# A change to a kernel

A Trainium2 kernel in raw Bass. Each change is traced through the code before it is run; then its result is given, and at the end why.

## The inputs

From the reference program:

~~~python
kernel_name = 'mk_xattn_ffn_d1_seqx_r4_72a2ea'
~~~

The reference program's inputs, by name, type and shape:

~~~text
x: float32 [32, 128, 256]
ctx_1024: float32 [32, 128, 256]
L0_xattn_igate_kernel: float32 [768, 4]
L0_xattn_igate_bias: float32 [4]
L0_xattn_fgate_kernel: float32 [768, 4]
L0_xattn_fgate_bias: float32 [4]
L0_xattn_outnorm_scale: float32 [256]
L0_ffn_router_w: float32 [8, 256]
L0_ffn_w1: float32 [8, 256, 1024]
L0_ffn_w2: float32 [8, 1024, 256]
~~~

## The kernel

This version passes the check below. Parts that the changes do not touch are left out, as marked.

~~~python
from contextlib import ExitStack
import numpy as np
import concourse.bass as bass
from concourse import mybir
ALU = mybir.AluOpType
ACT = mybir.ActivationFunctionType
AX = mybir.AxisListType
F32, F16, BF16, I32 = mybir.dt.float32, mybir.dt.float16, mybir.dt.bfloat16, mybir.dt.int32
P = 128
NB, S, D = 32, 128, 256
NH, DH = 4, 64
NE, HID = 8, 1024
G = 4
NG = NB // G
NT = NB * S
CK = D // P
MK = HID // P
R = G * NH
FG = 32
PARTS = 3
KP = 32 * (PARTS - 1) + 32
ROW = D + 4
# ... lines 23 to 26 left out
WSCALE = 16.0
W1, W2 = CK * HID, MK * D
EPS = 1e-5
# ... lines 30 to 32 left out
C_EBASE = C_W8 + NE
# ... lines 34 to 45 left out
def after(eng, sem, value):
    if isinstance(value, int) and value <= 0:
        return
    eng.wait_ge(sem, value)
def apart(eng, sem):
    eng.sem_inc(sem, 1)
def build(nc, x, ctx_in, ig_k, ig_b, fg_k, fg_b, gamma, router_w, w1, w2, cf, cb, pad_rows, out):
    with ExitStack() as stack:
# ... lines 54 to 61 left out
        cst = sb("cst", [P, C_F32])
# ... lines 63 to 70 left out
        gate_b = sb("gate_b", [FG + R, 1])
# ... lines 72 to 75 left out
        xt = [sb(f"xt{p}", [P, G, D]) for p in range(2)]
        vt = [sb(f"vt{p}", [P, G, NH, DH + 1]) for p in range(2)]
        xn = sb("xn", [P, G, D])
        st1 = sb("st1", [P, G, 6])
        mv1 = sb("mv1", [P, G, 2])
# ... lines 81 to 88 left out
        gmn = sb("gmn", [R, P])
        gcs = sb("gcs", [R, P])
        gi = sb("gi", [R, P])
# ... lines 92 to 98 left out
        en = [sb(f"en{p}", [P, R]) for p in range(2)]
# ... lines 100 to 102 left out
        ss = sb("ss", [P, R])
        n0 = sb("n0", [P, R])
        n1 = sb("n1", [P, R])
        n2 = sb("n2", [P, R])
        hv = sb("hv", [P, R])
# ... lines 108 to 114 left out
        sq = xn2[:, :, :].rearrange("p b (h d) -> p (b h) d", h=NH)
        ctn = [sb(f"ctn{p}", [P, G, D]) for p in range(2)]
        rT = sb("rT", [P, G, CK, P])
        rowb = [sb(f"rowb{p}", [P, G, ROW]) for p in range(2)]
        lg = sb("lg", [P, G, NE])
        lg2 = sb("lg2", [P, G, NE])
        eq = sb("eq", [P, G, NE])
        key = sb("key", [P, G, NE])
        m1 = sb("m1", [P, G])
        m2 = sb("m2", [P, G])
        km1 = sb("km1", [P, G])
        km2 = sb("km2", [P, G])
        oh1 = sb("oh1", [P, G, NE])
        oh2 = sb("oh2", [P, G, NE])
        msk = sb("msk", [P, G, NE], F16)
        cum = sb("cum", [P, NE], F16)
        csum = sb("csum", [P, NE])
        sf = sb("sf", [P, 2, G])
        d21 = sb("d21", [P, G])
        e21 = sb("e21", [P, G])
        den = sb("den", [P, G])
        c1 = sb("c1", [P, G])
        c2 = sb("c2", [P, G])
        rb = sb("rb", [P, G, NE])
        a1 = sb("a1", [P, G, NE])
        a2 = sb("a2", [P, G, NE])
        slot = [sb(f"slot{p}", [P, 2, G], I32) for p in range(2)]
        tok = sb("tok", [P, G])
        wcv = [sb(f"wcv{p}", [P, 2 * (W1 + W2)], F16) for p in range(2)]
        wring = sb("wring", [P, RING, 2 * (W1 + W2)], F16)
        wst = [wring[:, p, :].bitcast(F32) for p in range(2)]
# ... lines 146 to 170 left out
        T0, T1, KE, KO, DE, DO, UB, SF = bank
        TB, KB, DB = [T0, T1], [KE, KO], [DE, DO]
        LG, RK = DE[:, 0:G * NE], DO[:, 0:G * NE]
# ... lines 174 to 179 left out
        s_x = [sem(f"x_loaded{p}") for p in range(2)]
# ... lines 181 to 184 left out
        s_bn1 = sem("x_stats")
        s_mv1 = sem("x_mean_var")
        s_ve1 = sem("x_var_eps")
        s_rs1 = sem("x_rstd")
        s_xn = sem("x_normed")
        s_tq = sem("qk_transposed")
        s_qk = sem("qk_copied")
# ... lines 192 to 194 left out
        s_ga = sem("gate_abs")
        s_ge = sem("gate_exp")
        s_gl = sem("gate_log")
        s_gmn = sem("gate_min")
        s_gcs = sem("gate_cumsum")
        s_gi = sem("gate_input")
# ... lines 201 to 203 left out
        s_pt = sem("gate_parts")
# ... lines 205 to 207 left out
        s_en = sem("neg_logd_exp")
# ... lines 209 to 213 left out
        s_u = sem("pv_copied")
        s_sq = sem("pv_squared")
        s_ss = sem("pv_sumsq")
        s_n = sem("normaliser_steps")
        s_hrs = sem("head_rstd")
# ... lines 219 to 222 left out
        s_bn2 = sem("x1_stats")
        s_mv2 = sem("x1_mean_var")
        s_ve2 = sem("x1_var_eps")
        s_rs2 = sem("x1_rstd")
# ... lines 227 to 230 left out
        s_rTc = sem("x1n_T_copied")
        s_lg = sem("logits_ready")
        s_lgc = sem("logits_copied")
        s_rk = sem("router_steps")
        s_km = sem("top_two_steps")
        s_sl = sem("slot_steps")
        s_sf = sem("slot_sums")
        s_cu = sem("count_steps")
        s_mt = sem("meta_steps")
        s_msk = sem("expert_masks")
        s_e21 = sem("router_exp")
        s_rank = sem("ranks_ready")
        s_slot = sem("slots_ready")
        s_meta = sem("row_meta")
        s_sc = [sem(f"rows_scattered{p}") for p in range(2)]
        s_w16 = sem("second_weights_scaled")
# ... lines 247 to 270 left out
        s_apart = {n: sem(f"waits_apart_{n}") for n in ("sp", "pe", "dve", "pool")}
        N_CST = 16 * (7 + 2 * G)
        N_PREP = 7
        def groups(eng, step):
# ... lines 275 to 286 stand in the diff
            with eng.Fori(1, TILES // RING - 1) as it:
                for i in range(RING):
                    tile(RING * it + i, i, it)
# ... lines 290 to 293 left out
        def _(sp):
            gk_i = ig_k.rearrange("(c p) h -> p c h", p=P)
            gk_f = fg_k.rearrange("(c p) h -> p c h", p=P)
            sp.dma_start(xt[0][:, :, :], x[0:G].rearrange("b p d -> p b d")).then_inc(s_x[0], 16)
            sp.dma_start(cst[:, :], cf).then_inc(s_cst, 16)
            sp.dma_start(gate_w[:, :, 0, :], gk_i).then_inc(s_cst, 16)
            sp.dma_start(gate_w[:, :, 1, :], gk_f).then_inc(s_cst, 16)
            for b in range(G):
                sp.dma_start(gate_b[NH * b:NH * b + NH, :], ig_b.rearrange("(h o) -> h o", o=1)).then_inc(s_cst, 16)
                sp.dma_start(gate_b[FG + NH * b:FG + NH * b + NH, :], fg_b.rearrange("(h o) -> h o", o=1)).then_inc(s_cst, 16)
# ... lines 304 to 319 left out
            def load_w(g, p, q):
# ... lines 321 to 324 left out
                sp.dma_start(wst[p][:, W1:W1 + W2].rearrange("p (m n) -> p m n", m=MK),
                             w2[bass.ds(g, 1)].rearrange("o (m p) n -> p (o m) n", p=P)).then_inc(s_wst[p], 16)
            def copy_x(g, p, q):
                sp.wait_ge(s_x[p], 16 * (q + 1))
                apart(sp, s_apart["sp"])
                after(sp, s_xn2, G * (g - 1))
                after(sp, s_x1o[p], 16 * q)
                sp.dma_start(x1[p][:, :, :], xt[p][:, :, :]).then_inc(s_xc[p], 16)
            def store_x1(g, p, q):
                sp.wait_ge(s_x1, g + 1)
                sp.dma_start(out[bass.ds(g * G * P, G * P), :].rearrange("(b p) d -> p b d", p=P),
                             x1[p][:, :, :]).then_inc(s_x1o[p], 16)
            def store_w(g, p, q):
# ... lines 338 to 344 stand in the diff
                if t:
                    load_w(*t)
                    copy_x(*t)
                if m:
                    store_w(*m)
                    store_x1(*m)
# ... lines 351 to 354 left out
            groups(sp, step)
            sp.wait_ge(s_tab, 1)
            for p in range(2):
                sp.wait_ge(s_sc[p], 16 * 2 * G * NG // 2)
                sp.wait_ge(s_wo[p], 16 * NG // 2)
# ... lines 360 to 377 left out
        def _(pe):
            pe.wait_ge(s_cst, N_CST)
            for c in range(CK):
                mm = pe.transpose(SF[:, c * NE:(c + 1) * NE], rw[:, c * P:(c + 1) * P], ident[0:NE, 0:NE])
            mm.then_inc(s_rwt, 1)
            pe.wait_ge(s_rwc, 1)
            pe.wait_ge(s_prep, N_PREP + 1)
            pe.wait_ge(s_prepg, 3)
            def turn(g, p, q, b):
# ... lines 387 to 393 stand in the diff
                    pe.transpose(TB[b % 2][:, j * P:(j + 1) * P], xn[:, b, j * P:(j + 1) * P], ident)
                for j in range(CK):
                    mm = pe.transpose(TB[b % 2][:, (CK + j) * P:(CK + j + 1) * P],
                                      ctn[p][:, b, j * P:(j + 1) * P], ident)
                mm.then_inc(s_tq, 1)
            def gates(g, p, q, b):
                pe.wait_ge(s_qk, G * g + b + 1)
                if b == 0:
                    after(pe, s_en, g)
                for j in range(2 * CK):
                    mm = pe.matmul(SF[0:FG + R, 0:P], gate_wb[:, j, b, :], qkT[p][:, b, j, :],
                                   start=(b == 0 and j == 0), stop=(b == G - 1 and j == 2 * CK - 1))
                mm.then_inc(s_gt, 1)
            def neg_logd_turn(g, p, q):
                pe.wait_ge(s_gnm, g + 1)
                after(pe, s_en, g)
                apart(pe, s_apart["pe"])
                pe.transpose(SF[:, 3 * P:3 * P + R], gnm[:, :], ident[0:R, 0:R]).then_inc(s_nT, 1)
            def logd(g, p, q, h):
# ... lines 413 to 429 left out
            def scores(g, p, q, h):
                after(pe, s_ct, 2 * (2 * g + h))
                for b2 in range(2):
                    b = 2 * h + b2
                    for hp in range(2):
                        for par in range(2):
                            rows_ = slice(DH * par, DH * par + DH)
                            o = KB[par][:, (2 * b2 + hp) * P:(2 * b2 + hp + 1) * P]
                            mm = pe.matmul(o, qkT[p][rows_, b, CK + hp, :], qkT[p][rows_, b, hp, :],
                                           start=True, stop=True)
                mm.then_inc(s_kq, 1)
            def values(g, p, q, b):
                pe.wait_ge(s_ct, 2 * (2 * g + b // 2 + 1))
                pe.wait_ge(s_vc, g + 1)
                after(pe, s_u, G * g + b)
                after(pe, s_sq, G * g + b)
                for h4 in range(NH):
                    c0 = (2 * (b % 2) + h4 // 2) * P
                    mm = pe.matmul(UB[:, h4 * (DH + 1):(h4 + 1) * (DH + 1)],
                                   ct[b // 2][:, h4 % 2, c0:c0 + P], vt[p][:, b, h4, :],
                                   start=True, stop=True)
# ... lines 451 to 457 stand in the diff
                                          xn2[:, 2 * h + b2, j * P:(j + 1) * P], ident)
                mm.then_inc(s_rt, 1)
            def logits(g, p, q):
                after(pe, s_dt, 4 * (min(g + 2, NG) if isinstance(g, int) else g + 2) - 1)
                for b in range(G):
                    pe.wait_ge(s_rTc, 2 * g + b // 2 + 1)
                    for j in range(CK):
                        mm = pe.matmul(LG[:, b * NE:(b + 1) * NE], rT[:, b, j, :], rwT[:, j, :],
                                       start=(j == 0), stop=(j == CK - 1))
                mm.then_inc(s_lg, 1)
            def ranks(g, p, q):
                pe.wait_ge(s_msk, g + 1)
                after(pe, s_dt, 4 * (min(g + 2, NG) if isinstance(g, int) else g + 2))
                after(pe, s_cu, 2 * g)
                pe.matmul(RK, tri_h[:, :], msk[:, :, :], start=True, stop=False, skip_group_check=True)
                for n in range(1, G):
                    pe.matmul(RK[:, n * NE:], ones_h[:, :], msk[:, 0:G - n, :], start=False,
                              stop=False, skip_group_check=True)
                for b in range(G):
# ... lines 477 to 519 stand in the diff
            XP, YP, HPS = SF, [KE, KO, UB], [DE, DO]
            xp = XP[:, 0:CK * P].bitcast(F16)
            def turn(i, k, it):
                pe.wait_ge(s_xr[k], 16 * (it + 1))
                after(pe, s_xtc, i)
                xr = xrow[k][:, :].bitcast(F16)
                for j in range(2 * CK):
                    mm = pe.transpose(xp[:, j * P:(j + 1) * P], xr[:, j * P:(j + 1) * P], ident_h[:, :])
                mm.then_inc(s_xtp, 1)
# ... lines 529 to 569 left out
        def _(act):
            def turned(g, p, q, b):
                act.wait_ge(s_tq, G * g + b + 1)
                if b == 0:
                    after(act, s_kq, 2 * (g - 1))
                act.activation(qkT[p][:, b, :, :], TB[b % 2][:, :].rearrange("p (j n) -> p j n", j=2 * CK),
                               ACT.Copy).then_inc(s_qk, 1)
            def log_sigmoid(g, p, q):
                act.wait_ge(s_gt, G * (g + 1))
                after(act, s_gcs, g)
                act.activation(ga[:, :], SF[FG:FG + R, 0:P], ACT.Abs, bias=gate_b[FG:FG + R, :]).then_inc(s_ga, 1)
                act.wait_ge(s_ga, g + 1)
                act.activation(ge[:, :], ga[:, :], ACT.Exp, scale=-1.0).then_inc(s_ge, 1)
                act.wait_ge(s_ge, g + 1)
                act.activation(gl_[:, :], ge[:, :], ACT.Ln, bias=1.0).then_inc(s_gl, 1)
            def exp_neg_logd(g, p, q):
                act.wait_ge(s_nT, g + 1)
                after(act, s_n, 5 * (g - 1))
                act.activation(en[p][:, :], SF[:, 3 * P:3 * P + R], ACT.Exp).then_inc(s_en, 1)
            def decay(g, p, q, h):
                for par in range(2):
                    act.wait_ge(s_d, 2 * (2 * g + h) + par + 1)
                    after(act, s_ct, 2 * (2 * g + h - 2) + par + 1)
                    act.activation(dt_[h][:, par, :], DB[par][:, :], ACT.Exp).then_inc(s_dt, 1)
            def values(g, p, q, b):
                act.wait_ge(s_pv, G * g + b + 1)
                if b == 0:
                    after(act, s_tt, g)
                    after(act, s_n, 5 * g)
                    after(act, s_rt, 2 * g)
                    after(act, s_lo, g)
                    after(act, s_hi, g)
                hd = UB[:, 0:NH * (DH + 1)].rearrange("p (h d) -> p h d", h=NH)
                act.activation(u[:, NH * b:NH * (b + 1), :], hd, ACT.Copy).then_inc(s_u, 1)
                act.activation(sq[:, NH * b:NH * (b + 1), :], hd[:, :, 0:DH], ACT.Square).then_inc(s_sq, 1)
            def split_w1(g, p, q):
# ... lines 606 to 613 stand in the diff
                               ).then_inc(s_wh2, 1)
            def row_high(g, p, q):
                act.wait_ge(s_xn2, G * (g + 1))
                after(act, s_sc[p], 16 * 2 * G * q)
                act.activation(rowb[p][:, :, 0:D // 2].bitcast(F16), xn2[:, :, :], ACT.Copy).then_inc(s_hi, 1)
            def router_turned(g, p, q, h):
                act.wait_ge(s_rt, 2 * g + h + 1)
                if h == 0:
                    after(act, s_lg, g)
                act.activation(rT[:, 2 * h:2 * h + 2, :, :],
                               TB[h][:, :].rearrange("p (b j n) -> p b j n", b=2, j=CK),
                               ACT.Copy).then_inc(s_rTc, 1)
            def router_exp(g, p, q):
# ... lines 627 to 665 stand in the diff
            def gelu(i, a):
                act.wait_ge(s_h, 2 * i + a + 1)
                after(act, s_glo, 2 * i + a - 1)
                act.activation(gf[a], HPS[a][:, :], ACT.Gelu, scale=1.0 / WSCALE).then_inc(s_gf, 1)
                after(act, s_m2, 2 * i + a - 1)
                act.activation(gh[a][:, :, :], HPS[a][:, :].rearrange("p (m n) -> p m n", m=4), ACT.Gelu,
                               scale=1.0 / WSCALE).then_inc(s_gh, 1)
            def cross(i, k):
# ... lines 674 to 676 left out
                act.activation(yc[:, :], YP[k][:, D:2 * D], ACT.Copy, scale=cw[k][:, :]).then_inc(s_yc, 1)
# ... lines 678 to 687 left out
        def _(dve):
# ... lines 689 to 691 left out
            dve.memset(cum[:, :], 0.0).then_inc(s_prep, 1)
            dve.memset(gate_wb[:, :, :, :], 0.0).then_inc(s_prep, 1)
            dve.wait_ge(s_cst, N_CST)
            dve.tensor_tensor(gate_w[:, CK:2 * CK, :, :], gate_w[:, CK:2 * CK, :, :],
                              gate_w[:, 2 * CK:3 * CK, :, :], ALU.add).then_inc(s_prep, 1)
            dve.wait_ge(s_prep, N_PREP - 1)
            for b in range(G):
                for i in range(2):
                    cp = dve.tensor_copy(gate_wb[:, :, b, FG * i + NH * b:FG * i + NH * (b + 1)],
# ... lines 701 to 704 left out
            dve.tensor_copy(rwT[:, :, :], SF[:, 0:CK * NE].rearrange("p (c e) -> p c e", c=CK)).then_inc(s_rwc, 1)
            dve.wait_ge(s_prep, N_PREP)
# ... lines 707 to 723 stand in the diff
                for b in range(G):
                    dve.tensor_scalar(xn[:, b, :], xt[p][:, b, :], mv1[:, b, 0:1], rs1[:, b:b + 1],
                                      ALU.subtract, ALU.mult).then_inc(s_xn, 1)
            def ctx_means(g, p, q):
                dve.wait_ge(s_c[p], 16 * (q + 1))
                after(dve, s_vm, g)
                dve.reduce_sum(vsum[:, :], ctn[p][:, :, :].rearrange("p b (h d) -> p (b h) d", h=NH), AX.X
# ... lines 731 to 733 left out
                dve.tensor_scalar(vmean[:, :], vsum[:, :], 1.0 / DH, None, ALU.mult).then_inc(s_vm, 1)
            def scores(g, p, q, h):
                dve.wait_ge(s_kq, 2 * g + h + 1)
                after(dve, s_pv, G * (g - 1) + 2 * h + 2)
                for par in range(2):
                    dve.wait_ge(s_dt, 2 * (2 * g + h) + par + 1)
                    dve.scalar_tensor_tensor(ct[h][:, par, :], KB[par][:, :], DH ** -0.5, dt_[h][:, par, :],
                                             ALU.mult, ALU.mult).then_inc(s_ct, 1)
            def x1_stats(g, p, q):
                dve.wait_ge(s_x1, g + 1)
                for b in range(G):
                    after(dve, s_mv2, G * (g - 1) + b + 1)
                    dve.bn_stats(st2[:, b, :], x1[p][:, b, :]).then_inc(s_bn2, 1)
                after(dve, s_xn2, G * g)
                after(dve, s_ve2, g)
                for b in range(G):
                    dve.wait_ge(s_bn2, G * g + b + 1)
                    apart(dve, s_apart["dve"])
                    dve.bn_aggr(mv2[:, b, :], st2[:, b, :]).then_inc(s_mv2, 1)
            def x1_norm(g, p, q):
                dve.wait_ge(s_rs2, g + 1)
                after(dve, s_rt, 2 * g)
                after(dve, s_hi, g)
                after(dve, s_lo, g)
                for b in range(G):
                    dve.tensor_scalar(xn2[:, b, :], x1[p][:, b, :], mv2[:, b, 0:1], rs2[:, b:b + 1],
                                      ALU.subtract, ALU.mult).then_inc(s_xn2, 1)
            def split_w1(g, p, q):
# ... lines 762 to 876 stand in the diff
                dve.tensor_tensor_scan(gcs[:, :], gmn[:, :], gl_[:, :], 0.0, ALU.add, ALU.subtract).then_inc(s_gcs, 1)
                dve.wait_ge(s_gcs, g + 1)
                dve.wait_ge(s_gi, g + 1)
                dve.tensor_tensor(gm[:, 0, :], gi[:, :], gcs[:, :], ALU.add).then_inc(s_ng, 1)
                dve.wait_ge(s_ng, g + 1)
                dve.tensor_tensor_scan(gm[:, 1, :], gm[:, 0, :], gm[:, 0, :], 3e38, ALU.min, ALU.min).then_inc(s_gmx, 1)
# ... lines 883 to 888 stand in the diff
                dve.tensor_tensor(gr[:, :, :], gm[:, :, :], parts[p][0:R, :, :], ALU.subtract).then_inc(s_gr, 1)
                dve.wait_ge(s_gr, 3 * g + 1)
                dve.tensor_copy(parts[p][32:32 + R, :, :], gr[:, :, :]).then_inc(s_pt, 1)
                dve.tensor_copy(grb[:, :, :], gr[:, :, :]).then_inc(s_gr, 1)
                dve.wait_ge(s_gr, 3 * g + 2)
                dve.tensor_tensor(gr2[:, :, :], gr[:, :, :], grb[:, :, :], ALU.subtract).then_inc(s_gr, 1)
                dve.wait_ge(s_gr, 3 * g + 3)
                dve.tensor_copy(parts[p][64:64 + R, :, :], gr2[:, :, :]).then_inc(s_pt, 1)
                dve.wait_ge(s_pt, PARTS * (g + 1))
                dve.tensor_tensor(mblk[p][:, :, :], parts[p][:, 1:2, :].to_broadcast([KP, NH, P]),
                                  cbf[0:KP, B_HMASK:B_HMASK + NH].unsqueeze(2).to_broadcast([KP, NH, P]),
                                  ALU.mult).then_inc(s_mb, 1)
            def head_norm(g, p, q):
                dve.wait_ge(s_hrs, g + 1)
                dve.wait_ge(s_ss, g + 1)
                dve.tensor_tensor(sq, u[:, :, 0:DH], hrs[:, :].unsqueeze(2).to_broadcast([P, R, DH]),
                                  ALU.mult).then_inc(s_tt, 1)
# ... lines 906 to 934 stand in the diff
            dve.tensor_copy(tok[:, :], cst[:, C_TOK:C_TOK + G])
            dve.tensor_copy(ones_h[:, :], cbf[:, B_ONES:B_ONES + P]).then_inc(s_prep, 1)
            groups(dve, step)
            step = [0]
            def link(ins):
                step[0] += 1
                ins.then_inc(s_tb, 1)
                dve.wait_ge(s_tb, step[0])
            i_b = cst[:, C_TILE:C_TILE + TILES]
            dve.wait_ge(s_cnt, 1)
            dve.wait_ge(s_lo, NG)
            link(dve.tensor_copy(ncnt[:, :], T0[:, 0:NE]))
            link(dve.tensor_tensor(te3[:, :, :], ncnt[:, :].unsqueeze(2).to_broadcast([P, NE, NB]),
# ... lines 948 to 1003 left out
        def _(pool):
# ... lines 1005 to 1017 left out
            def centre(g, p, q):
                pool.wait_ge(s_vm, g + 1)
                pool.wait_ge(s_c[p], 16 * (q + 1))
                after(pool, s_pv, G * (g - 1))
                pool.tensor_tensor(vt[p][:, :, :, 0:DH].rearrange("p b h d -> p (b h) d"),
                                   ctn[p][:, :, :].rearrange("p b (h d) -> p (b h) d", h=NH),
                                   vmean[:, :].unsqueeze(2).to_broadcast([P, R, DH]),
                                   ALU.subtract).then_inc(s_vc, 1)
            def head_rstd(g, p, q):
                pool.wait_ge(s_n, 5 * g + 5)
                after(pool, s_tt, g)
                pool.tensor_tensor(hrs[:, :], hv[:, :], mhalf[:, :], ALU.pow).then_inc(s_hrs, 1)
            def residual(g, p, q):
                pool.wait_ge(s_tg, g + 1)
                pool.wait_ge(s_xc[p], 16 * (q + 1))
                pool.tensor_tensor(x1[p][:, :, :], x1[p][:, :, :], xn2[:, :, :], ALU.add).then_inc(s_x1, 1)
            def x1_rstd(g, p, q):
                pool.wait_ge(s_mv2, G * (g + 1))
                after(pool, s_rs2, g)
                apart(pool, s_apart["pool"])
                pool.tensor_scalar(ve2[:, :], mv2[:, :, 1], EPS, None, ALU.add).then_inc(s_ve2, 1)
                pool.wait_ge(s_ve2, g + 1)
                after(pool, s_xn2, G * g)
                pool.tensor_tensor(rs2[:, :], ve2[:, :], mhalf[:, 0:G], ALU.pow).then_inc(s_rs2, 1)
            def split_w2(g, p, q):
                pool.wait_ge(s_wh2, g + 1)
                v = wcv[p][:, 2 * W1:].rearrange("p (m k n) -> p m k n", m=MK, k=2)
                pool.tensor_tensor(v[:, :, 1, :], wst[p][:, W1:W1 + W2].rearrange("p (m n) -> p m n", m=MK),
                                   v[:, :, 0, :], ALU.subtract).then_inc(s_wl2, 1)
            def row_low(g, p, q):
                pool.wait_ge(s_hi, g + 1)
                pool.tensor_tensor(rowb[p][:, :, D // 2:D].bitcast(F16), xn2[:, :, :],
                                   rowb[p][:, :, 0:D // 2].bitcast(F16), ALU.subtract).then_inc(s_lo, 1)
            def scatter(g, p, q, half):
                if half == 0:
                    pool.wait_ge(s_lo, g + 1)
                    pool.wait_ge(s_meta, g + 1)
                    pool.wait_ge(s_slot, 2 * (g + 1))
                    apart(pool, s_apart["pool"])
                for b in (0, 1) if half == 0 else (2, 3):
                    for k in range(2):
# ... lines 1059 to 1081 stand in the diff
                pool.wait_ge(s_x1o[p], 16 * NG // 2)
            pool.wait_ge(s_init, 32)
            def tile(i, k, it):
# ... lines 1085 to 1087 left out
                apart(pool, s_apart["pool"])
                pool.indirect_dma_start(
                    out=out[:, :], out_offset=bass.IndirectOffsetOnAxis(ap=dst[k][:, 0:1], axis=0),
                    in_=yo[k], in_offset=None, compute_op=ALU.add).then_inc(s_sa, 16)
# ... lines 1092 to 1135 left out
~~~

## The check

Each version is built for the chip and then run in the instruction-level simulator with its race detector on. The run must end, and the outputs must be finite and agree with the reference within bounds. A version can fail by a data race, a semaphore race, a deadlock, NaN or inf, wrong values, a read of memory that it has not written, or a refusal by the build. The simulator fills memory that was never written with NaN and refuses most reads of bytes that still belong to an earlier tile. The race detector takes semaphore waits and drains, with what follows from them, as order. Queue order serves between TensorE's matmuls and transposes, except in the row-tile case below; on another engine it does not order a compute instruction's write after an earlier compute instruction's read, whatever the distance. It also counts as data races, when nothing orders them, two engines on one PSUM bank and 32-partition quadrant, reads included; two matmuls from different row tiles of one tiling mode into one bank and quadrant; and two Pool instructions in which different Q7 cores both read or both write the same 16 partitions, the cores being counted from each operand's start partition. A wait on an engine's compute instruction covers its earlier compute instructions. Most reads of SBUF or PSUM bytes last written under another tensor's name are refused, padding included.

## Change 1, to the kernel above

~~~diff
--- before.py
+++ after.py
@@ -275,12 +275,12 @@
             def group(g):
                 return (g, g % 2, g // 2) if 0 <= g < NG else None
             for t in range(-1, 3):
-                step(group(t + 1), group(t), group(t - 1))
+                step(group(t + 1), group(t), group(t - 1), group(t - 2))
             with eng.Fori(2, NG // 2) as q:
-                step((2 * q, 0, q), (2 * q - 1, 1, q - 1), (2 * q - 2, 0, q - 1))
-                step((2 * q + 1, 1, q), (2 * q, 0, q), (2 * q - 1, 1, q - 1))
-            for t in range(NG - 1, NG + 1):
-                step(group(t + 1), group(t), group(t - 1))
+                step((2 * q, 0, q), (2 * q - 1, 1, q - 1), (2 * q - 2, 0, q - 1), (2 * q - 3, 1, q - 2))
+                step((2 * q + 1, 1, q), (2 * q, 0, q), (2 * q - 1, 1, q - 1), (2 * q - 2, 0, q - 1))
+            for t in range(NG - 1, NG + 2):
+                step(group(t + 1), group(t), group(t - 1), group(t - 2))
         def tiles(eng, tile):
             for i in range(RING):
                 tile(i, i, 0)
@@ -338,7 +338,7 @@
                 sp.wait_ge(s_wl1, g + 1)
                 sp.wait_ge(s_wl2, g + 1)
                 sp.dma_start(wsplit[bass.ds(g, 1)].rearrange("o p n -> (o p) n"), wcv[p][:, :]).then_inc(s_wo[p], 16)
-            def step(n, t, m):
+            def step(n, t, m, l):
                 if n:
                     load_x(*n)
                     load_c(*n)
@@ -387,7 +387,7 @@
                 pe.wait_ge(s_xn, G * g + b + 1)
                 after(pe, s_qk, G * g + b - 1)
                 if b < 2:
-                    after(pe, s_rTc, 2 * (g - 2) + b + 1)
+                    after(pe, s_rTc, 2 * (g - 3) + b + 1)
                 if b == 0:
                     pe.wait_ge(s_c[p], 16 * (q + 1))
                 for j in range(CK):
@@ -451,7 +451,7 @@
                 mm.then_inc(s_pv, 1)
             def router_turn(g, p, q, h):
                 pe.wait_ge(s_xn2, G * g + 2 * h + 2)
-                after(pe, s_qk, G * (min(g + 2, NG) if isinstance(g, int) else g + 2))
+                after(pe, s_qk, G * (min(g + 3, NG) if isinstance(g, int) else g + 3))
                 for b2 in range(2):
                     for j in range(CK):
                         mm = pe.transpose(TB[h][:, (2 * b2 + j) * P:(2 * b2 + j + 1) * P],
@@ -477,43 +477,34 @@
                     mm = pe.matmul(RK[:, b * NE:(b + 1) * NE], ones_h[:, :], cum[:, :], start=False,
                                    stop=(b == G - 1), skip_group_check=True)
                 mm.then_inc(s_rank, 1)
-            def step(n, t, m):
+            def step(n, t, m, l):
                 if t:
-                    logd(*t, 0)
-                    scores(*t, 0)
+                    for h in range(2):
+                        logd(*t, h)
+                        scores(*t, h)
+                if n:
+                    turn(*n, 0)
+                    turn(*n, 1)
+                    gates(*n, 0)
+                    turn(*n, 2)
+                    gates(*n, 1)
+                    turn(*n, 3)
+                    gates(*n, 2)
+                    gates(*n, 3)
                 if m:
                     router_turn(*m, 0)
                     router_turn(*m, 1)
                 if t:
-                    logd(*t, 1)
-                    scores(*t, 1)
-                if n:
-                    turn(*n, 0)
-                    turn(*n, 1)
+                    values(*t, 0)
                 if m:
                     logits(*m)
                 if t:
-                    values(*t, 0)
-                if n:
-                    gates(*n, 0)
-                    turn(*n, 2)
-                if t:
-                    values(*t, 1)
-                if n:
-                    gates(*n, 1)
-                    turn(*n, 3)
-                if t:
-                    values(*t, 2)
-                if n:
-                    gates(*n, 2)
-                if t:
-                    values(*t, 3)
-                if n:
-                    gates(*n, 3)
+                    for b in range(1, G):
+                        values(*t, b)
+                if n:
+                    neg_logd_turn(*n)
                 if m:
                     ranks(*m)
-                if n:
-                    neg_logd_turn(*n)
             groups(pe, step)
             pe.wait_ge(s_meta, NG)
             pe.matmul(T0[:, 0:NE], ones_h[:, :], cum[:, :], start=True, stop=True).then_inc(s_cnt, 1)
@@ -606,8 +597,9 @@
                 act.wait_ge(s_wst[p], 32 * (q + 1))
                 after(act, s_wo[p], 16 * q)
                 act.activation(wcv[p][:, 0:W1], wst[p][:, 0:W1], ACT.Copy, scale=WSCALE).then_inc(s_wh1, 1)
+            def scale_w2(g, p, q):
+                act.activation(wst[p][:, W1:W1 + W2], wst[p][:, W1:W1 + W2], ACT.Copy, scale=WSCALE).then_inc(s_w16, 1)
             def split_w2(g, p, q):
-                act.activation(wst[p][:, W1:W1 + W2], wst[p][:, W1:W1 + W2], ACT.Copy, scale=WSCALE).then_inc(s_w16, 1)
                 act.wait_ge(s_w16, g + 1)
                 act.activation(wcv[p][:, 2 * W1:].rearrange("p (m k n) -> p m k n", m=MK, k=2)[:, :, 0, :],
                                wst[p][:, W1:W1 + W2].rearrange("p (m n) -> p m n", m=MK), ACT.Copy
@@ -627,39 +619,29 @@
                 act.wait_ge(s_rk, 10 * g + 8)
                 after(act, s_meta, g)
                 act.activation(e21[:, :], d21[:, :], ACT.Exp).then_inc(s_e21, 1)
-            def step(n, t, m):
+            def step(n, t, m, l):
                 if t:
                     decay(*t, 0)
+                    split_w1(*t)
+                    decay(*t, 1)
+                    scale_w2(*t)
+                if n:
+                    for b in range(G):
+                        turned(*n, b)
+                if n:
+                    log_sigmoid(*n)
                 if m:
                     row_high(*m)
                     router_turned(*m, 0)
                     router_turned(*m, 1)
                 if t:
-                    decay(*t, 1)
-                if n:
-                    turned(*n, 0)
-                    turned(*n, 1)
-                if t:
-                    values(*t, 0)
-                if n:
-                    turned(*n, 2)
-                if t:
-                    values(*t, 1)
-                if n:
-                    turned(*n, 3)
-                if t:
-                    values(*t, 2)
-                    values(*t, 3)
+                    split_w2(*t)
+                    for b in range(G):
+                        values(*t, b)
+                if n:
+                    exp_neg_logd(*n)
                 if m:
                     router_exp(*m)
-                if t:
-                    split_w1(*t)
-                if n:
-                    log_sigmoid(*n)
-                if t:
-                    split_w2(*t)
-                if n:
-                    exp_neg_logd(*n)
             act.wait_ge(s_cst, N_CST)
             groups(act, step)
             HPS, YP = [DE, DO], [KE, KO, UB]
@@ -707,17 +689,49 @@
             w8 = cst[:, C_W8:C_W8 + NE].unsqueeze(1).to_broadcast([P, G, NE])
             def spread(t):
                 return t[:, :].unsqueeze(2).to_broadcast([P, G, NE])
-            def x_stats(g, p, q):
-                dve.wait_ge(s_x[p], 16 * (q + 1))
-                for b in range(G):
-                    after(dve, s_mv1, G * (g - 1) + b + 1)
-                    dve.bn_stats(st1[:, b, :], xt[p][:, b, :]).then_inc(s_bn1, 1)
-                after(dve, s_xn, G * g)
-                after(dve, s_ve1, g)
-                for b in range(G):
-                    dve.wait_ge(s_bn1, G * g + b + 1)
-                    apart(dve, s_apart["dve"])
-                    dve.bn_aggr(mv1[:, b, :], st1[:, b, :]).then_inc(s_mv1, 1)
+            def x_stats_and_head_var(n, m):
+                if n:
+                    gn, pn, qn = n
+                    dve.wait_ge(s_x[pn], 16 * (qn + 1))
+                    after(dve, s_mv1, G * gn)
+                if m:
+                    g, p, q = m
+                    dve.wait_ge(s_en, g + 1)
+                    dve.wait_ge(s_u, G * (g + 1))
+                    after(dve, s_n, 5 * g)
+                    dve.scalar_tensor_tensor(n0[:, :], u[:, :, DH], -1.0, u[:, :, DH], ALU.mult, ALU.max
+                                             ).then_inc(s_n, 1)
+                if n:
+                    dve.bn_stats(st1[:, 0, :], xt[pn][:, 0, :]).then_inc(s_bn1, 1)
+                if m:
+                    dve.wait_ge(s_n, 5 * g + 1)
+                    dve.tensor_tensor(n2[:, :], n0[:, :], en[p][:, :], ALU.max).then_inc(s_n, 1)
+                if n:
+                    dve.bn_stats(st1[:, 1, :], xt[pn][:, 1, :]).then_inc(s_bn1, 1)
+                if m:
+                    dve.wait_ge(s_n, 5 * g + 2)
+                    dve.tensor_scalar(n1[:, :], n2[:, :], 1e-6, None, ALU.add).then_inc(s_n, 1)
+                    dve.wait_ge(s_sq, G * (g + 1))
+                    dve.reduce_sum(ss[:, :], sq, AX.X).then_inc(s_ss, 1)
+                    dve.wait_ge(s_n, 5 * g + 3)
+                    dve.scalar_tensor_tensor(n2[:, :], n1[:, :], EPS, n1[:, :], ALU.mult, ALU.mult
+                                             ).then_inc(s_n, 1)
+                if n:
+                    dve.bn_stats(st1[:, 2, :], xt[pn][:, 2, :]).then_inc(s_bn1, 1)
+                if m:
+                    dve.wait_ge(s_ss, g + 1)
+                    dve.wait_ge(s_n, 5 * g + 4)
+                    after(dve, s_hrs, g)
+                    dve.scalar_tensor_tensor(hv[:, :], ss[:, :], 1.0 / DH, n2[:, :], ALU.mult, ALU.add
+                                             ).then_inc(s_n, 1)
+                if n:
+                    dve.bn_stats(st1[:, 3, :], xt[pn][:, 3, :]).then_inc(s_bn1, 1)
+                    after(dve, s_xn, G * gn)
+                    after(dve, s_ve1, gn)
+                    for b in range(G):
+                        dve.wait_ge(s_bn1, G * gn + b + 1)
+                        apart(dve, s_apart["dve"])
+                        dve.bn_aggr(mv1[:, b, :], st1[:, b, :]).then_inc(s_mv1, 1)
             def x_norm(g, p, q):
                 dve.wait_ge(s_rs1, g + 1)
                 after(dve, s_tq, G * g)
@@ -762,115 +776,77 @@
                 dve.wait_ge(s_wh1, g + 1)
                 dve.scalar_tensor_tensor(wcv[p][:, W1:2 * W1], wst[p][:, 0:W1], WSCALE, wcv[p][:, 0:W1],
                                          ALU.mult, ALU.subtract).then_inc(s_wl1, 1)
-            def top_two(t, m):
-                if t:
-                    gt, pt, _ = t
-                    dve.wait_ge(s_en, gt + 1)
-                    dve.wait_ge(s_u, G * (gt + 1))
-                    after(dve, s_n, 5 * gt)
-                if m:
-                    g = m[0]
-                    dve.wait_ge(s_lg, g + 1)
-                    after(dve, s_rk, 10 * g)
-                    dve.tensor_copy(lg[:, :, :], LG.rearrange("p (b e) -> p b e", b=G)).then_inc(s_lgc, 1)
-                if t:
-                    dve.scalar_tensor_tensor(n0[:, :], u[:, :, DH], -1.0, u[:, :, DH], ALU.mult, ALU.max
-                                             ).then_inc(s_n, 1)
-                if m:
-                    dve.wait_ge(s_lgc, g + 1)
-                    dve.reduce_max(m1[:, :], lg[:, :, :], AX.X).then_inc(s_rk, 1)
-                if t:
-                    dve.wait_ge(s_n, 5 * gt + 1)
-                    dve.tensor_tensor(n2[:, :], n0[:, :], en[pt][:, :], ALU.max).then_inc(s_n, 1)
-                if m:
-                    dve.wait_ge(s_rk, 10 * g + 1)
-                    dve.tensor_tensor(eq[:, :, :], lg[:, :, :], spread(m1), ALU.is_equal).then_inc(s_rk, 1)
-                if t:
-                    dve.wait_ge(s_n, 5 * gt + 2)
-                    dve.tensor_scalar(n1[:, :], n2[:, :], 1e-6, None, ALU.add).then_inc(s_n, 1)
-                if m:
-                    dve.wait_ge(s_rk, 10 * g + 2)
-                    dve.tensor_tensor(key[:, :, :], eq[:, :, :], w8, ALU.mult).then_inc(s_rk, 1)
-                if t:
-                    dve.wait_ge(s_n, 5 * gt + 3)
-                    dve.scalar_tensor_tensor(n2[:, :], n1[:, :], EPS, n1[:, :], ALU.mult, ALU.mult
-                                             ).then_inc(s_n, 1)
-                if m:
-                    dve.wait_ge(s_rk, 10 * g + 3)
-                    dve.reduce_max(km1[:, :], key[:, :, :], AX.X).then_inc(s_km, 1)
-                    dve.wait_ge(s_km, 4 * g + 1)
-                    dve.tensor_tensor(oh1[:, :, :], w8, spread(km1), ALU.is_equal).then_inc(s_km, 1)
-                if t:
-                    dve.wait_ge(s_sq, G * (gt + 1))
-                    dve.reduce_sum(ss[:, :], sq, AX.X).then_inc(s_ss, 1)
-                if m:
-                    dve.wait_ge(s_km, 4 * g + 2)
-                    dve.scalar_tensor_tensor(lg2[:, :, :], oh1[:, :, :], -3e38, lg[:, :, :], ALU.mult, ALU.add
-                                             ).then_inc(s_rk, 1)
-                if t:
-                    dve.wait_ge(s_ss, gt + 1)
-                    dve.wait_ge(s_n, 5 * gt + 4)
-                    after(dve, s_hrs, gt)
-                    dve.scalar_tensor_tensor(hv[:, :], ss[:, :], 1.0 / DH, n2[:, :], ALU.mult, ALU.add
-                                             ).then_inc(s_n, 1)
-                if m:
-                    dve.wait_ge(s_rk, 10 * g + 4)
-                    dve.reduce_max(m2[:, :], lg2[:, :, :], AX.X).then_inc(s_rk, 1)
-                    dve.wait_ge(s_rk, 10 * g + 5)
-                    dve.tensor_tensor(eq[:, :, :], lg2[:, :, :], spread(m2), ALU.is_equal).then_inc(s_rk, 1)
-                    after(dve, s_e21, g)
-                    dve.tensor_tensor(d21[:, :], m2[:, :], m1[:, :], ALU.subtract).then_inc(s_rk, 1)
-                    dve.wait_ge(s_rk, 10 * g + 6)
-                    dve.tensor_tensor(key[:, :, :], eq[:, :, :], w8, ALU.mult).then_inc(s_rk, 1)
-                    dve.wait_ge(s_rk, 10 * g + 8)
-                    dve.reduce_max(km2[:, :], key[:, :, :], AX.X).then_inc(s_km, 1)
-                    dve.wait_ge(s_km, 4 * g + 3)
-                    dve.tensor_tensor(oh2[:, :, :], w8, spread(km2), ALU.is_equal).then_inc(s_km, 1)
-                    dve.wait_ge(s_km, 4 * g + 4)
-                    dve.tensor_tensor(key[:, :, :], oh1[:, :, :], oh2[:, :, :], ALU.add).then_inc(s_rk, 1)
-                    dve.wait_ge(s_rk, 10 * g + 9)
-                    dve.tensor_copy(msk[:, :, :], key[:, :, :]).then_inc(s_msk, 1)
-                    dve.reduce_sum(csum[:, :], key[:, :, :].rearrange("p b e -> p e b"), AX.X).then_inc(s_rk, 1)
-            def gates_and_slots(n, m):
-                if n:
-                    gn, pn, _ = n
-                    dve.wait_ge(s_ga, gn + 1)
-                    dve.tensor_scalar(gmn[:, :], SF[FG:FG + R, 0:P], gate_b[FG:FG + R, :], 0.0, ALU.add, ALU.min
-                                      ).then_inc(s_gmn, 1)
-                    dve.tensor_scalar(gi[:, :], SF[0:R, 0:P], gate_b[0:R, :], -1.0, ALU.add, ALU.mult
-                                      ).then_inc(s_gi, 1)
-                if m:
-                    g, p, q = m
-                    dve.wait_ge(s_rank, g + 1)
-                    dve.wait_ge(s_rk, 10 * g + 10)
-                    dve.tensor_tensor(rb[:, :, :], RK.rearrange("p (b e) -> p b e", b=G),
-                                      cst[:, C_EBASE:C_EBASE + NE].unsqueeze(1).to_broadcast([P, G, NE]),
-                                      ALU.add).then_inc(s_sl, 1)
-                    dve.tensor_tensor(cum[:, :], cum[:, :], csum[:, :], ALU.add).then_inc(s_cu, 2)
-                    dve.wait_ge(s_e21, g + 1)
-                    dve.tensor_scalar(den[:, :], e21[:, :], 1.0, None, ALU.add).then_inc(s_mt, 1)
-                    dve.wait_ge(s_sl, 3 * g + 1)
-                    dve.tensor_tensor(a1[:, :, :], oh1[:, :, :], rb[:, :, :], ALU.mult).then_inc(s_sl, 1)
-                    dve.tensor_tensor(a2[:, :, :], oh2[:, :, :], rb[:, :, :], ALU.mult).then_inc(s_sl, 1)
-                    dve.wait_ge(s_mt, 5 * g + 1)
-                    dve.reciprocal(c1[:, :], den[:, :]).then_inc(s_mt, 1)
-                    after(dve, s_sc[p], 16 * 2 * G * q)
-                    dve.wait_ge(s_sl, 3 * g + 3)
-                    for k, a in enumerate((a1, a2)):
-                        dve.reduce_sum(sf[:, k, :], a[:, :, :], AX.X).then_inc(s_sf, 1)
-                    dve.wait_ge(s_mt, 5 * g + 2)
-                    dve.tensor_tensor(c2[:, :], e21[:, :], c1[:, :], ALU.mult).then_inc(s_mt, 1)
-                    dve.wait_ge(s_sf, 2 * g + 2)
-                    dve.tensor_copy(slot[p][:, :, :], sf[:, :, :]).then_inc(s_slot, 2)
-                    dve.wait_ge(s_mt, 5 * g + 3)
-                    dve.tensor_tensor(den[:, :], c1[:, :], c2[:, :], ALU.subtract).then_inc(s_mt, 1)
-                    dve.tensor_scalar(rowb[p][:, :, D + 2], c2[:, :], 1.0 / WSCALE, None, ALU.mult)
-                    dve.tensor_scalar(rowb[p][:, :, D + 3], km1[:, :], -1.0, float(NE), ALU.mult, ALU.add)
-                    dve.tensor_copy(rowb[p][:, :, D].bitcast(I32), tok[:, :]).then_inc(s_mt, 1)
-                    dve.wait_ge(s_mt, 5 * g + 5)
-                    dve.tensor_scalar(tok[:, :], tok[:, :], float(G * P), None, ALU.add)
-                    dve.tensor_scalar(rowb[p][:, :, D + 1], den[:, :], 1.0 / WSCALE, None, ALU.mult
-                                      ).then_inc(s_meta, 1)
+            def top_two(g, p, q):
+                dve.wait_ge(s_lg, g + 1)
+                after(dve, s_rk, 10 * g)
+                dve.tensor_copy(lg[:, :, :], LG.rearrange("p (b e) -> p b e", b=G)).then_inc(s_lgc, 1)
+                dve.wait_ge(s_lgc, g + 1)
+                dve.reduce_max(m1[:, :], lg[:, :, :], AX.X).then_inc(s_rk, 1)
+                dve.wait_ge(s_rk, 10 * g + 1)
+                dve.tensor_tensor(eq[:, :, :], lg[:, :, :], spread(m1), ALU.is_equal).then_inc(s_rk, 1)
+                dve.wait_ge(s_rk, 10 * g + 2)
+                dve.tensor_tensor(key[:, :, :], eq[:, :, :], w8, ALU.mult).then_inc(s_rk, 1)
+                dve.wait_ge(s_rk, 10 * g + 3)
+                dve.reduce_max(km1[:, :], key[:, :, :], AX.X).then_inc(s_km, 1)
+                dve.wait_ge(s_km, 4 * g + 1)
+                dve.tensor_tensor(oh1[:, :, :], w8, spread(km1), ALU.is_equal).then_inc(s_km, 1)
+                dve.wait_ge(s_km, 4 * g + 2)
+                dve.scalar_tensor_tensor(lg2[:, :, :], oh1[:, :, :], -3e38, lg[:, :, :], ALU.mult, ALU.add
+                                         ).then_inc(s_rk, 1)
+                dve.wait_ge(s_rk, 10 * g + 4)
+                dve.reduce_max(m2[:, :], lg2[:, :, :], AX.X).then_inc(s_rk, 1)
+                dve.wait_ge(s_rk, 10 * g + 5)
+                dve.tensor_tensor(eq[:, :, :], lg2[:, :, :], spread(m2), ALU.is_equal).then_inc(s_rk, 1)
+                after(dve, s_e21, g)
+                dve.tensor_tensor(d21[:, :], m2[:, :], m1[:, :], ALU.subtract).then_inc(s_rk, 1)
+                dve.wait_ge(s_rk, 10 * g + 6)
+                dve.tensor_tensor(key[:, :, :], eq[:, :, :], w8, ALU.mult).then_inc(s_rk, 1)
+                dve.wait_ge(s_rk, 10 * g + 8)
+                dve.reduce_max(km2[:, :], key[:, :, :], AX.X).then_inc(s_km, 1)
+                dve.wait_ge(s_km, 4 * g + 3)
+                dve.tensor_tensor(oh2[:, :, :], w8, spread(km2), ALU.is_equal).then_inc(s_km, 1)
+                dve.wait_ge(s_km, 4 * g + 4)
+                dve.tensor_tensor(key[:, :, :], oh1[:, :, :], oh2[:, :, :], ALU.add).then_inc(s_rk, 1)
+                dve.wait_ge(s_rk, 10 * g + 9)
+                dve.tensor_copy(msk[:, :, :], key[:, :, :]).then_inc(s_msk, 1)
+                dve.reduce_sum(csum[:, :], key[:, :, :].rearrange("p b e -> p e b"), AX.X).then_inc(s_rk, 1)
+            def gates_biased(g, p, q):
+                dve.wait_ge(s_ga, g + 1)
+                dve.tensor_scalar(gmn[:, :], SF[FG:FG + R, 0:P], gate_b[FG:FG + R, :], 0.0, ALU.add, ALU.min
+                                  ).then_inc(s_gmn, 1)
+                dve.tensor_scalar(gi[:, :], SF[0:R, 0:P], gate_b[0:R, :], -1.0, ALU.add, ALU.mult
+                                  ).then_inc(s_gi, 1)
+            def slots(g, p, q):
+                dve.wait_ge(s_rank, g + 1)
+                dve.wait_ge(s_rk, 10 * g + 10)
+                dve.tensor_tensor(rb[:, :, :], RK.rearrange("p (b e) -> p b e", b=G),
+                                  cst[:, C_EBASE:C_EBASE + NE].unsqueeze(1).to_broadcast([P, G, NE]),
+                                  ALU.add).then_inc(s_sl, 1)
+                dve.tensor_tensor(cum[:, :], cum[:, :], csum[:, :], ALU.add).then_inc(s_cu, 2)
+                dve.wait_ge(s_e21, g + 1)
+                dve.tensor_scalar(den[:, :], e21[:, :], 1.0, None, ALU.add).then_inc(s_mt, 1)
+                dve.wait_ge(s_sl, 3 * g + 1)
+                dve.tensor_tensor(a1[:, :, :], oh1[:, :, :], rb[:, :, :], ALU.mult).then_inc(s_sl, 1)
+                dve.tensor_tensor(a2[:, :, :], oh2[:, :, :], rb[:, :, :], ALU.mult).then_inc(s_sl, 1)
+                dve.wait_ge(s_mt, 5 * g + 1)
+                dve.reciprocal(c1[:, :], den[:, :]).then_inc(s_mt, 1)
+                after(dve, s_sc[p], 16 * 2 * G * q)
+                dve.wait_ge(s_sl, 3 * g + 3)
+                for k, a in enumerate((a1, a2)):
+                    dve.reduce_sum(sf[:, k, :], a[:, :, :], AX.X).then_inc(s_sf, 1)
+                dve.wait_ge(s_mt, 5 * g + 2)
+                dve.tensor_tensor(c2[:, :], e21[:, :], c1[:, :], ALU.mult).then_inc(s_mt, 1)
+                dve.wait_ge(s_sf, 2 * g + 2)
+                dve.tensor_copy(slot[p][:, :, :], sf[:, :, :]).then_inc(s_slot, 2)
+                dve.wait_ge(s_mt, 5 * g + 3)
+                dve.tensor_tensor(den[:, :], c1[:, :], c2[:, :], ALU.subtract).then_inc(s_mt, 1)
+                dve.tensor_scalar(rowb[p][:, :, D + 2], c2[:, :], 1.0 / WSCALE, None, ALU.mult)
+                dve.tensor_scalar(rowb[p][:, :, D + 3], km1[:, :], -1.0, float(NE), ALU.mult, ALU.add)
+                dve.tensor_copy(rowb[p][:, :, D].bitcast(I32), tok[:, :]).then_inc(s_mt, 1)
+                dve.wait_ge(s_mt, 5 * g + 5)
+                dve.tensor_scalar(tok[:, :], tok[:, :], float(G * P), None, ALU.add)
+                dve.tensor_scalar(rowb[p][:, :, D + 1], den[:, :], 1.0 / WSCALE, None, ALU.mult
+                                  ).then_inc(s_meta, 1)
             def scans(g, p, q):
                 dve.wait_ge(s_gl, g + 1)
                 dve.wait_ge(s_gmn, g + 1)
@@ -883,6 +859,7 @@
                 dve.wait_ge(s_gmx, g + 1)
                 after(dve, s_nT, g)
                 dve.tensor_tensor(gnm[:, :], gm[:, 1, :], gcs[:, :], ALU.subtract).then_inc(s_gnm, 1)
+            def gate_parts(g, p, q):
                 after(dve, s_d, 4 * (g - 1))
                 dve.tensor_copy(parts[p][0:R, :, :], gm[:, :, :]).then_inc(s_pt, 1)
                 dve.wait_ge(s_pt, PARTS * g + 1)
@@ -906,29 +883,32 @@
                 dve.wait_ge(s_tt, g + 1)
                 dve.tensor_tensor(xn2[:, :, :], xn2[:, :, :], gam[:, :].unsqueeze(1).to_broadcast([P, G, D]),
                                   ALU.mult).then_inc(s_tg, 1)
-            def step(n, t, m):
-                if m:
-                    x1_norm(*m)
-                if n:
-                    x_stats(*n)
+            def step(n, t, m, l):
+                x_stats_and_head_var(n, m)
                 if t:
                     scores(*t, 0)
                 if n:
                     x_norm(*n)
+                if m:
+                    head_norm(*m)
                 if t:
                     scores(*t, 1)
-                top_two(t, m)
                 if n:
                     ctx_means(*n)
                 if t:
                     split_w1(*t)
-                gates_and_slots(n, m)
-                if t:
-                    head_norm(*t)
-                if n:
+                if m:
+                    x1_stats(*m)
+                if n:
+                    gates_biased(*n)
                     scans(*n)
-                if t:
-                    x1_stats(*t)
+                if m:
+                    x1_norm(*m)
+                if n:
+                    gate_parts(*n)
+                if m:
+                    top_two(*m)
+                    slots(*m)
             dve.tensor_copy(ident_h[:, :], ident)
             dve.wait_ge(s_cbf, 1)
             dve.tensor_copy(tri_h[:, :], cbf[:, B_TRI:B_TRI + P])
@@ -1059,23 +1039,24 @@
                         pool.indirect_dma_start(
                             out=rows[:, :], out_offset=bass.IndirectOffsetOnAxis(ap=slot[p][:, k, b:b + 1], axis=0),
                             in_=rowb[p][:, b, :], in_offset=None).then_inc(s_sc[p], 16)
-            def step(n, t, m):
+            def step(n, t, m, l):
                 if n:
                     x_rstd(*n)
+                if m:
+                    head_rstd(*m)
+                if n:
+                    centre(*n)
+                if m:
+                    residual(*m)
+                if l:
+                    scatter(*l, 0)
+                if m:
+                    x1_rstd(*m)
+                if l:
+                    scatter(*l, 1)
                 if m:
                     row_low(*m)
                 if t:
-                    head_rstd(*t)
-                if n:
-                    centre(*n)
-                if m:
-                    scatter(*m, 0)
-                if t:
-                    residual(*t)
-                if m:
-                    scatter(*m, 1)
-                if t:
-                    x1_rstd(*t)
                     split_w2(*t)
             groups(pool, step)
             for p in range(2):
~~~

### Trace

1. Hunks in order.
- `groups`: adds a fourth stage `l` = t-2, and the tail runs one step more.
- PE: the `turn` and `router_turn` waits shift by one group, and the step order changes.
- ACT: `scale_w2` is split out of `split_w2` (`wst`, s_w16), and the step is reordered.
- DVE: head variance joins `x_stats` (n0, n1, n2, ss, hv, st1). `top_two`, `gates_biased`, `slots` and `gate_parts` become separate. `head_norm` and `x1_stats` move from t to m.
- Pool: `head_rstd`, `residual` and `x1_rstd` move to m, `scatter` to l.
- SP: signature only.

2. Indices. NG = 8. Python steps are T = -1..2. `Fori(2, 4)` gives q = 2, 3, so T = 3..6, and the tail gives T = 7, 8, 9. At q = 2 the first call has n=4, t=3, m=2 and l=(1, 1, 0), and 1//2 = 0 = q-2. The second has l=(2, 0, 1). At T=9 only l=7 remains, so all eight groups scatter and `s_sc[p], 16 * 2 * G * NG // 2` is reachable.

3. T0/T1 sharing. In step T, `turn(n=T+1)` precedes `router_turn(m=T-1)`. `router_turn` waits s_qk ≥ 4(g+3) = 4(T+2), which is all of group T+1 copied. That work stands earlier on both PE and ACT. For m=7, `min(10, 8)` gives 32, the total. The next step's `turn` (g=T+2, b<2) waits s_rTc ≥ 2(T-1)+b+1, which is exactly `router_turned(T-1, b)`. For g=3 it is b+1, set in step T=1. No stale bank and no cycle.

4. xn2/sq alias. Step T runs `reduce_sum` of sq(T-1), `head_norm(T-1)` in place, residual, `x1_norm`, `router_turn`/`row_high`/`row_low`, then ACT `values(T)` writing sq. Does ACT wait for all of these? At b=0 it waits s_tt ≥ T, s_n ≥ 5T, s_rt ≥ 2T, s_lo ≥ T and s_hi ≥ T. Group T-1 supplies each of them. Residual's read precedes `row_low` on Pool and is covered by s_lo. `x1_norm` over residual's read is closed by s_rs2, which follows residual on Pool. `head_norm` over the `reduce_sum` read is closed by `dve.wait_ge(s_ss, g + 1)`. u is freed by the same s_tt and s_n.

5. en has two buffers. `exp_neg_logd(T+1)` writes en[p] last used by T-1, whose reader now runs in step T. It waits s_n ≥ 5(g-1) = 5T, so head variance of T-1 is complete. DVE does that at the top of step T, needing s_en ≥ T (set in step T-2) and s_u ≥ 4T (set in step T-1). Both are available.

6. Head variance internals. n2 is rewritten after s_n 5g+3, which proves n1's read done. hv waits s_ss, 5g+4 and s_hrs ≥ g. The group starts at s_n ≥ 5g. When n is None (T=7, 8) the m parts stand alone; when m is None (T=-1, 0) `gn, pn, qn` are still bound. st1 waits s_mv1 ≥ 4gn, stronger than the old per-b wait.

7. Same-engine DVE hazards after the interleaved waits went away. s_rk counts m1 1, eq 2, key 3, lg2 4, m2 5, eq 6, d21 7, key 8, key 9, csum 10. The key rewrite after km1's read is covered by s_km 4g+2 before lg2; the third key waits s_km 4g+3. csum is rewritten next group after cum's read: the den increment follows cum, and the wait on s_mt 5g+1 covers it. tok's add has no increment, but a wait on a later DVE increment, such as s_lgc of the next group, covers it. km1's read into D+3 is covered by s_mt 5g+5. Splitting out `gate_parts` keeps its order: gm[:,1] is waited through s_gmx beforehand, and the next scan's overwrite of gm follows the s_pt and s_gr waits.

8. Could the engines wait in a ring within step T?
- DVE scores(T,0), then x_norm(n), let PE pass scores(T,1) and turn(n).
- ACT turned(n) and log_sigmoid(n) need only PE gates(n).
- DVE scans(n) feed nothing circular: x1_norm(m) follows and needs x1_rstd(m).
- Pool reaches x1_rstd(m) after scatter(l,0), whose s_meta ≥ T-1 came at the end of DVE step T-1.
- ACT row_high(m) takes s_xn2; router_turned(m) feeds logits, which PE issues after values(T,0). values(T,0) needs s_ct, s_vc ≥ T+1 (centre(T), step T-1) and s_u ≥ 4T, all earlier.
- ACT values(T) needs row_low(m), which stands before Pool's `split_w2(T)`; that in turn needs ACT split_w2, placed before values.
- PE neg_logd(n) needs scans only; ranks(m) needs top_two(m); slots(m) needs s_e21, whose ACT predecessor exp_neg_logd needs neg_logd. No ring closes.

9. Pool and DVE: head_norm(m) needs head_rstd(m), which Pool runs after x_rstd(n). s_mv1 is ready because DVE finishes bn_aggr first. centre(n) needs ctx_means(n), after head_norm(m) on DVE; Pool's head_rstd stands before centre. It drains.

10. SP. `store_x1(T-1)` now waits for residual(T-1) in the same step T. DVE and Pool need for it only load_x(n) and copy_x(T-1), already issued. copy_x(T) waits s_xn2 ≥ 4(T-1), x1_norm(T-2) of step T-1. x1[p] reuse by copy_x(T+1) needs s_xn2 ≥ 4T and s_x1o, covering group T-1's readers. s_xc cannot run ahead of residual's wait, since copy_x(T+1) follows x1_norm(T-1).

11. rowb and slot live one step longer. In step T scatter(T-2) reads parity T, while row_high, row_low and slots write parity T-1. The waits s_sc[p] ≥ 128q in row_high and slots demand scatters through T-3, issued in step T-1 (8 DMAs × 16 each), and row_low follows row_high through s_hi. scatter(T-1) cannot add early, being behind s_lo and s_meta.

12. `scale_w2` follows split_w1's `s_wst[p], 32 * (q + 1)` wait; DVE split_w1 reads only 0:W1, and split_w2 waits s_w16. The load_w waits are left out, but their group relation is unchanged.

13. PSUM. The Trainium skill counts any two engines in one bank and quadrant as a collision. logits into DE waits s_dt ≥ 4(T+1)-1, past the par 0 read; ranks into DO waits 4(T+1). SF: gates wait s_en; s_gnm implies s_gi and s_gmn. UB waits s_u and s_sq. logd's own waits are left out; logd(T+1) still follows logits(T-1) and ranks(T-1) as before.

14. Weighing: no fault was found. The riskiest access is ACT's sq write into xn2 while m is still being processed; `after(act, s_lo, g)` with its sibling waits closes it. What remains is the left-out waits in load_x, load_w and logd. The forecast is a pass.

Verdict before the run: it passes the check (chance of passing: 88 in 100).

### Result

The version passed the check.

## Why change 1 passed

A near version deadlocked:

~~~text
DeadlockException: Deadlock detected!
simulate(): machine quiescent with 10 timeline(s) still parked — deadlock:
  Core 0: DVE waits for ACT, ACT waits for DVE.
  The program has branches, so an instruction said to be still to come may never run.
  Core 0: DVE is stuck at I-3648 (TensorScalarPtr, kernel.py:816): gate_abs (Sem125) is 2 and must be >= 3. ACT I-2820 (Activation, kernel.py:571) would add 1, but comes 2 instructions after I-2817, where ACT is stuck; 3 more instructions would add to it.
[cut]
~~~

From that version to this one:

~~~diff
--- before.py
+++ after.py
@@ -629,9 +629,8 @@
                     for b in range(G):
                         turned(*n, b)
+                if n:
+                    log_sigmoid(*n)
                 if m:
                     row_high(*m)
-                if n:
-                    log_sigmoid(*n)
-                if m:
                     router_turned(*m, 0)
                     router_turned(*m, 1)
~~~

The easiest break was a ring between ACT and DVE inside one step. DVE runs `gates_biased(*n)` before `x1_norm(*m)`, and `gates_biased` opens with `dve.wait_ge(s_ga, g + 1)`. ACT raises s_ga in `log_sigmoid` and later runs `row_high`, which waits `act.wait_ge(s_xn2, G * (g + 1))`, raised by `x1_norm`. This version keeps `log_sigmoid(*n)` ahead of `row_high(*m)` on ACT, so s_ga comes first and DVE reaches `x1_norm`.

The near version has those two the other way round. Its message fits: gate_abs is 2 and must be at least 3, so g = 2 for n, the step is t = 1, and m = 0. That is the first step in which both n and m exist. The ACT instruction that would add 1 is queued behind the one where ACT is stuck. ACT's own wait is cut from the message; it is likely `row_high`'s wait for s_xn2 to reach 4. The rule comes from the code's waits and each engine's program order: an instruction behind a blocked one cannot raise the semaphore that frees it.

On a chip. No chip run of this version is shown, and a pass in the simulator leaves that open.

The trace in hindsight. The forecast was right. Step 8 decided it: it ran gates, `log_sigmoid`, scans, `x1_norm` and `row_high` as a chain, but never said that the chain needs `log_sigmoid` ahead of `row_high` on ACT, and step 14 named another risk.

Step 7 is false in "the third key waits s_km 4g+3": the line is `dve.wait_ge(s_km, 4 * g + 4)`.

Step 8 is false in "need only PE gates(n)": `log_sigmoid` also has `after(act, s_gcs, g)`, met by the previous group's scans. Its "neg_logd(n) needs scans only" omits `after(pe, s_en, g)`, met one step earlier.

Step 10 is false in "need for it only load_x(n) and copy_x(T-1)": on Pool `centre(*n)` stands before `residual(*m)` and waits for s_c, which `load_c(*n)` feeds, and for `ctx_means(*n)`. On DVE that follows `scores(*t, 1)`, whose `decay(*t, 1)` stands behind ACT's `split_w1(*t)` and its wait for `load_w(*t)`. SP issues both loads earlier in the same step, ahead of `store_x1(*m)`, so no ring closes.

Steps 12 and 13 rested partly on left-out lines; the pass settles those doubts for the simulator only.

To carry over. When work is reordered across pipeline stages on several in-order engines, set the per-step orders side by side and check, for each pair of engines, that every increment stands ahead of any wait that depends on it through the other engine.
